# A change to a kernel

A Trainium2 kernel in raw Bass. Each change is traced through the code before it is run; then its result is given, and at the end why.

## The inputs

From the reference program:

~~~python
kernel_name = 'mk_seq_postln_d1_jaxref_r8_3d908b'
~~~

The reference program's inputs, by name, type and shape:

~~~text
L0_attn_x: float32 [4, 1024, 128]
L0_attn_ln_w: float32 [128]
L0_attn_ln_b: float32 [128]
L0_attn_W_in: float32 [128, 512]
L0_attn_conv_w: float32 [256, 1, 4]
L0_attn_conv_b: float32 [256]
L0_attn_W_xproj: float32 [256, 136]
L0_attn_W_dt: float32 [8, 256]
L0_attn_b_dt: float32 [256]
L0_attn_A_log: float32 [256, 64]
L0_attn_D: float32 [256]
L0_attn_W_out: float32 [256, 128]
L0_ffn_router_w: float32 [4, 128, 4]
L0_ffn_router_b: float32 [4, 4]
L0_ffn_ln_g: float32 [4, 4, 128]
L0_ffn_ln_b: float32 [4, 4, 128]
L0_ffn_w1: float32 [4, 4, 128, 512]
L0_ffn_b1: float32 [4, 4, 512]
L0_ffn_w2: float32 [4, 4, 512, 128]
L0_ffn_b2: float32 [4, 4, 128]
~~~

## The kernel

This version passes the check below. Parts that the changes do not touch are left out, as marked.

~~~python
from contextlib import ExitStack
import numpy as np
import concourse.bass as bass
from concourse import mybir
B, L, H = 4, 1024, 128
DI, N, R, KC = 256, 64, 8, 4
NL, E, F = 4, 4, 512
P = 128
HALVES = DI // P
BP = B // 2
TC = 128
NCH = BP * (L // TC)
DB = 128
NBLK = DI // DB
CB = 512 // TC
QD = 2 * CB
NQ = DB // QD
NP = DB // CB
PARTS = 3
RI = 16
ROWS = PARTS * 2 * RI
NRT = NP // RI
CPT = 4
SEG = TC + 1
TS = TC // 64
NT = NCH * TS
TT = 512
NIT = BP * (L // TT)
EPS = 1e-5
IBLK = 544
GT = 4
NG = NT // GT
SLOTS = NCH // BP + 1
def build(nc, x, vecs, chan, a_log, ident, sel, w_in, w_xproj, w_dt, w_out,
# ... lines 35 to 38 left out
    ALU = mybir.AluOpType
    ACT = mybir.ActivationFunctionType
    AX = mybir.AxisListType
    rows_d = nc.dram_tensor("rows_d", (NIT, 2, DI // 64, ROWS, CB, TT), bf16).ap()
    bc_d = nc.dram_tensor("bc_d", (NIT, 2, P, TT), fp32).ap()
    x1_d = nc.dram_tensor("x1_d", (NCH, P, TS, H), fp32).ap()
    u_d = nc.dram_tensor("u_d", (NIT, 2, DI, TT), fp32).ap()
    sz_d = nc.dram_tensor("sz_d", (NIT, 2, DI, TT), fp32).ap()
    ctx = ExitStack()
    with ctx:
        def sb(name, shape, dt=fp32):
            return ctx.enter_context(nc.sbuf_tensor(name, shape, dt))
        def sem(name):
            return ctx.enter_context(nc.semaphore(name))
        PS = ctx.enter_context(nc.psum_tensor("PS", [P, 8, 512], fp32))
# ... lines 54 to 68 left out
        ARENA = 36200
        arena = sb("arena", [P, ARENA])
        BEHIND = 11100
        with nc.sbuf_tensor("behind", [P, BEHIND], fp32) as behind:
# ... lines 73 to 75 left out
        at_, space, limit = [0], [arena], [ARENA]
        def shaped(v, shape):
            if len(shape) == 2:
                v = v.rearrange("p (a b) -> p a b", b=shape[1])
            elif len(shape) == 3:
                v = v.rearrange("p (a b c) -> p a b c", b=shape[1], c=shape[2])
            elif len(shape) == 4:
                v = v.rearrange("p (a b c d) -> p a b c d", b=shape[1], c=shape[2], d=shape[3])
            return v
        def carve(n):
            at_[0] += n
            assert at_[0] <= limit[0], at_[0]
            return space[0][:, at_[0] - n:at_[0]]
        def take(*shape):
            return shaped(carve(int(np.prod(shape))), shape)
        def take_bf16(*shape):
            return shaped(carve(int(np.prod(shape)) // 2).bitcast(bf16), shape)
        at_[0] = 0
        xt = take(2, 4, H)
        xn = take(2, 4, H)
# ... lines 96 to 100 left out
        dtr_s = take(2, TT)
        rest = take(2, 2, HALVES, TT)
        mag, one_p = rest[:, 0], rest[:, 1]
        slip = take(2, HALVES, TT)
        assert at_[0] >= DB * SEG
        part = [[take_bf16(2, HALVES, TT) for _ in range(PARTS)] for _ in range(2)]
        assert at_[0] <= 2 * DB * SEG
        lg = take(2, HALVES, TT)
        rl = take(2, HALVES, TT)
        dd = take(2, 2, HALVES, TT)
        bc_t = take(2, TT)
        win_s = take(4 * P)
# ... lines 113 to 116 left out
        rs_a = take(2, 4)
        at_[0] = 0
        hb = take(2, DB * SEG)
        usz = take(2, HALVES, 2, TC)
        xres = take(TS, H)
        G = take(HALVES, TS * P)
        ysb = take(TS, DI)
        xsum = take(TS, H)
        x1c = take(TS, H)
        st_m = take(TS, 6)
        mv_m = take(TS, 2)
        rs_m = take(TS)
        at_[0] = 0
        space[0], limit[0] = behind, BEHIND
        dA = take(2, QD * SEG)
        dB = take(2, QD * SEG)
        rows = take_bf16(2, 2 * NRT, 512)
        bc = take(2 * 2 * TC)
        sel_t = behind[:, at_[0]:at_[0] + RI * P]
        cd = take(TS * 4, IBLK)
        space[0], limit[0] = arena, ARENA
        at_[0] = 0
        w1_s = take(2, E, F)
        w1g = take(2, E, F)
        w1p = parts_w1[:].rearrange("p (l w e f) -> p l w e f", l=2, w=2, e=E)
        xhT = parts_xh[:].rearrange("p (g w t) -> p g w t", g=2, w=2)
        w2_s = take(2, E * GT, H)
        bias1 = take(2, E * GT)
        X = take(NT, H)
        X1 = take(NT, H)
        xTs = take(2, GT * P)
        xg = take(GT, P)
        xhs = take(GT, P)
        hT = take(2, GT, 512)
        lgt = take(GT, E)
        mx = take(GT)
        ex = take(GT, E)
        sm = take(GT)
        pr = take(GT, E)
        rank = take(GT, E)
        order = take(GT, E, E)
        selp = take(GT, E)
        comb = take(2, GT * E)
        csum = take(2, GT)
        combT = take(2, GT * P)
        st_f = take(GT, 6)
        mv_f = take(GT, 2)
        rs_f = take(GT)
        xo = take(2, GT, H)
        passed = sem("passed")
        a_var = sem("a_var")
        a_rs = sem("a_rs")
        p_var = sem("p_var")
        p_rs = sem("p_rs")
        f_var = sem("f_var")
        f_rs = sem("f_rs")
        o_var = sem("o_var")
        o_rs = sem("o_rs")
        weights = sem("weights")
        a_start = sem("a_start")
        zeroed = sem("zeroed")
        prepared = sem("prepared")
        a_x = [sem(f"a_x{i}") for i in range(2)]
        a_xn = sem("a_xn")
        a_tp = sem("a_tp")
# ... lines 182 to 197 left out
        a_ln = sem("a_ln")
        a_p1 = sem("a_p1")
        a_rest = sem("a_rest")
        a_p2 = sem("a_p2")
        a_p3 = sem("a_p3")
# ... lines 203 to 217 left out
        slot_ready = sem("slot_ready")
        carried = sem("carried")
        y_done = sem("y_done")
        evacuated = sem("evacuated")
        c_spread = sem("c_spread")
        bc_in = sem("bc_in")
        x1_out = sem("x1_out")
        x_in = sem("x_in")
        post_in = sem("post_in")
        post_t = sem("post_t")
# ... lines 228 to 230 left out
        p_link = sem("p_link")
        post_done = sem("post_done")
        f_g = sem("f_g")
        f_bp = sem("f_bp")
        f_bias = sem("f_bias")
        f_xT = sem("f_xT")
        f_xhT = sem("f_xhT")
        f_xTs = sem("f_xTs")
        f_xhTs = sem("f_xhTs")
        f_lg = sem("f_lg")
        f_link = sem("f_link")
        f_rt = sem("f_rt")
        f_cts = sem("f_cts")
        f_h = sem("f_h")
        f_gelu = sem("f_gelu")
        f_y = sem("f_y")
        f_yb = sem("f_yb")
        f_xg = sem("f_xg")
        f_xhu = sem("f_xhu")
        f_upper = sem("f_upper")
        f_wp = sem("f_wp")
        f_xn = sem("f_xn")
        f_lm = sem("f_lm")
        f_cw = sem("f_cw")
        f_ct = sem("f_ct")
        f_cs = sem("f_cs")
        f_x0 = sem("f_x0")
        f_sum = sem("f_sum")
        f_fin = sem("f_fin")
        f_fl = sem("f_fl")
        rows_in = [sem(f"rows_in{i}") for i in range(2)]
        f_w = [sem(f"f_w{i}") for i in range(2)]
        f_out = [sem(f"f_out{i}") for i in range(2)]
        CARRY0, Y0, EV0, POST0, FIN0, DU0, X0, LG0, XH0 = NBLK, 2, 2, 1, 1, 1, 16, 1, 1
        A_STORES = 2 * (2 + 1)
        ROW_STORES = 2 * PARTS * 2
        F_LOADS = 16 * (E + 2)
        FS0, FY0 = NG * E, 2 * NG * E
        P_LINKS = 3
        HIDDEN = (0, 1, 6)
        LEAD = 0
        P_SUM, SUM_PARTS, P_EVACUATE = 4, 24, 30
        P_TURN, Q_GATE, P_PROJECT, Q_STATS, P_STORE = 1, 2, 11, 6, 22
        block = ctx.enter_context(nc.Block())
        def run_layers(eng, begin, step):
            def layer(at_layer, following):
                step(at_layer, 0, 0, None, True)
                with eng.Fori(0, NG // 2 - 1) as g2:
                    for gp in range(2):
                        step(at_layer, g2 * 2 + gp + 1, 1 - gp, None, True)
                step(at_layer, NG - 1, 1, following, following is not None)
            begin((0, 0, 0))
            layer((0, 0, 0), (1, 0, 1))
            with eng.Fori(1, NL // 2) as l2:
                layer((l2 * 2 - 1, l2 - 1, 1), (l2 * 2, l2, 0))
                layer((l2 * 2, l2, 0), (l2 * 2 + 1, l2, 1))
            layer((NL - 1, NL // 2 - 1, 1), None)
        def apart(eng):
            eng.sem_inc(passed, 1)
        def tokens(v, m, s):
            pair, c = m // (NCH // BP), m % (NCH // BP)
            return v[bass.ds(pair * 2, 2), bass.ds(c * TC + s * 64, 64), :].rearrange("b t h -> t b h")
        def load_bc(eng, m):
            for b in range(2):
                eng.dma_start(bc[N * b:N * b + N, bass.ds(m % 2 * 2 * TC, 2 * TC)].rearrange("n (i t) -> n i t", t=TC),
                              bc_d[m // CPT, b, :, bass.ds(m % CPT * TC, TC)].rearrange("(i n) t -> n i t", n=N)
                              ).then_inc(bc_in, 16)
        def load_rows(eng, m, kk):
            for v in range(2):
                for g in range(NRT):
                    eng.dma_start(rows[0:ROWS, kk, v * NRT + g, :].rearrange("r (j t) -> r j t", t=TC),
                                  rows_d[m // CPT, v, kk * NRT + g, :, :, bass.ds(m % CPT * TC, TC)]
                                  ).then_inc(rows_in[kk], 16)
        def seg(v):
            return v.rearrange("p (c s) -> p c s", s=SEG)
        def run_blocks(eng, emit, tail):
            emit(0, 0, 0, 0)
            for kk in range(1, NBLK):
                emit(0, kk, 1, 0)
            with eng.Fori(1, NCH) as m:
                for kk in range(NBLK):
                    emit(m, kk, 1, int(kk == 1))
            tail(NCH - 1)
        @block.sync
        def _(sp):
            for dst, src in ((ident_s[:], ident), (sel_t[0:ROWS, :], sel), (vecs_s[:], vecs),
# ... lines 317 to 320 left out
                             (b1_s[:], b1)):
                sp.dma_start(dst, src).then_inc(weights, 16)
            def load_x(pair, half, bb):
                sp.dma_start(xt[:, bb], x[bass.ds(pair * 2 + bb, 1), half * TT:(half + 1) * TT, :]
                             .rearrange("b (s p) h -> p (b s) h", p=P)).then_inc(a_x[bb], 16)
            for bb in range(2):
                load_x(0, 0, bb)
            with sp.Fori(0, BP) as bp:
                for half in range(2):
# ... lines 330 to 345 left out
                    for bb in range(2):
                        sp.wait_ge(a_p3, 2 * it + bb + 3)
                        apart(sp)
                        for w in range(PARTS):
                            for gl in range(2):
                                r0 = w * 2 * RI + bb * RI
                                sp.dma_start(
                                    rows_d[it].rearrange("v (gh gl) r j t -> gl r j (v gh) t", gl=2)
                                    [gl, r0:r0 + RI].rearrange("i j q t -> (i j) q t"),
                                    part[bb][w][64 * gl:64 * gl + 64].rearrange("p v h t -> p (v h) t")
                                    ).then_inc(a_rows, 16)
            for bb in range(2):
# ... lines 358 to 362 left out
            def emit(m, kk, before, post):
                blk = m * NBLK + kk
                if before:
                    sp.wait_ge(du_ready, (blk - 1) * NP + DU0)
                    apart(sp)
                    if kk == 0:
                        sp.wait_ge(bc_in, 32 * m)
                        apart(sp)
                        load_bc(sp, m)
                    load_rows(sp, m, kk)
                if kk == 1:
                    sp.wait_ge(post_done, m + POST0)
                    apart(sp)
                    for i, dram in enumerate((u_d, sz_d)):
                        for h in range(HALVES):
                            sp.dma_start(usz[:, i, h, :, :], dram[m // CPT, :, h * P:(h + 1) * P,
                                                                  bass.ds(m % CPT * TC, TC)]
                                         .rearrange("b p t -> p b t")).then_inc(post_in, 16)
                    for s in range(TS):
                        sp.dma_start(xres[:, s, :], tokens(x, m, s)).then_inc(post_in, 16)
            run_blocks(sp, emit, lambda m: None)
            sp.wait_ge(carried, NCH * NBLK + CARRY0)
            sp.wait_ge(x1_out, 16 * NCH + X0)
            for dst in (X, X1):
                sp.dma_start(dst.rearrange("p (m s) h -> p m (s h)", s=TS),
                             x1_d.rearrange("m p s h -> p m (s h)")).then_inc(x_in, 16)
            sp.wait_ge(post_done, NCH + POST0)
            with sp.Fori(0, NL // 2) as l2:
                for lp in range(2):
                    l = l2 * 2 + lp
                    sp.wait_ge(f_y, NG * E * (l + 1))
                    sp.dma_start(w1_s[:, lp],
                                 w1[l].rearrange("e h f -> h e f")).then_inc(f_w[lp], 16)
                    for e in range(E):
                        sp.dma_start(w2_s[:, lp, e * GT:(e + 1) * GT], w2[l, e].rearrange("(c p) h -> p c h", p=P)
                                     ).then_inc(f_w[lp], 16)
                    sp.dma_start(b2_s[:, lp], b2[l]).then_inc(f_w[lp], 16)
            with sp.Fori(0, NG // 2) as g2:
                for gp in range(2):
                    g = g2 * 2 + gp
                    sp.wait_ge(f_fin, g + 1 + FIN0)
                    apart(sp)
                    for s in range(GT):
                        sp.dma_start(tokens(out, g * (GT // TS) + s // TS, s % TS), xo[:, gp, s, :]
                                     ).then_inc(f_out[gp], 16)
            sp.wait_ge(f_out[0], 8 * NT + 64)
            sp.wait_ge(f_out[1], 8 * NT + 64)
        @block.gpsimd
        def _(pool):
            nc.gpsimd.memset(xi[:, :, :, 0:KC - 1], 0.0).then_inc(a_pad, 1)
            nc.gpsimd.memset(carry[:], 0.0).then_inc(zeroed, 1)
            nc.gpsimd.memset(neg_half[:], -0.5).then_inc(zeroed, 1)
            nc.gpsimd.memset(euler[:], float(np.e)).then_inc(zeroed, 1)
            pool.wait_ge(zeroed, 3)
            def rsqrt(rs, asked, answered, count):
                pool.wait_ge(asked, count)
                nc.gpsimd.tensor_tensor(rs, rs, neg_half[:, 0:rs.shape[-1]], ALU.pow).then_inc(answered, 1)
                pool.wait_ge(answered, count)
                apart(pool)
            nc.gpsimd.memset(dA, 0.0).then_inc(prepared, 1)
            pool.wait_ge(prepared, 3)
            nc.gpsimd.memset(cd, 0.0).then_inc(zeroed, 1)
            pool.wait_ge(zeroed, 4)
            pool.sem_inc(a_stored, 16)
            pool.sem_inc(a_rows, 16)
            pool.sem_inc(a_p3, 2)
            pool.sem_inc(carried, CARRY0)
            pool.sem_inc(y_done, Y0)
            pool.sem_inc(evacuated, EV0)
            pool.sem_inc(post_done, POST0)
            pool.sem_inc(du_ready, DU0)
            pool.sem_inc(x1_out, X0)
            pool.sem_inc(post_t, 1)
            pool.sem_inc(f_lg, LG0)
            pool.sem_inc(f_xhT, XH0)
            pool.sem_inc(f_y, FY0)
            pool.sem_inc(f_gelu, 3)
            pool.sem_inc(f_fin, FIN0)
            pool.sem_inc(f_out[0], 64)
            pool.sem_inc(f_out[1], 64)
            with pool.Fori(0, BP) as bp:
                for half in range(2):
                    it = bp * 2 + half
                    for bb in range(2):
                        rsqrt(rs_a[:, bb], a_var, a_rs, 2 * it + bb + 1)
                    for bb in range(2):
                        pool.wait_ge(a_p1, 2 * it + bb + 1)
                        nc.gpsimd.tensor_tensor(rest[:, bb], dd[:, bb], part[bb][0], ALU.subtract).then_inc(a_rest, 1)
                    for bb in range(2):
                        pool.wait_ge(a_p2, 2 * it + bb + 1)
                        nc.gpsimd.tensor_tensor(part[bb][2], rest[:, bb], part[bb][1], ALU.subtract).then_inc(a_p3, 1)
            pool.wait_ge(a_p3, 2 * NIT + 2)
            pool.wait_ge(a_end, 4)
            def emit(m, kk, before, post):
                blk = m * NBLK + kk
                if kk == 1:
                    pool.wait_ge(y_done, blk - 1 + Y0)
                    pool.wait_ge(bc_in, 32 * (m + 1))
                    pool.wait_ge(carried, blk + CARRY0)
                    for b in range(2):
                        dst = cd[64 * b:64 * b + 64].rearrange("p g (i s) -> p g i s", s=34)[:, :, :, b]
                        src = bc[64 * b:64 * b + 64, bass.ds(m % 2 * 2 * TC + TC, TC)].rearrange(
                            "p (g i) -> p g i", i=16)
                        nc.gpsimd.tensor_copy(dst, src).then_inc(c_spread, 1)
                    pool.wait_ge(c_spread, 2 * m + 2)
                pool.wait_ge(carried, blk - NBLK + 1 + CARRY0)
                slot = m % (NCH // BP)
                for q in range(NQ):
                    if before or q > 1:
                        pool.wait_ge(scan_done, blk * NQ + q - 1)
                    nc.gpsimd.tensor_copy(seg(dB[:, q % 2])[:, :, 0],
                                          carry[:, slot, kk * DB + q * QD:kk * DB + (q + 1) * QD]
                                          ).then_inc(slot_ready, 1)
                    if post and q == Q_STATS + 2:
                        rsqrt(rs_m, p_var, p_rs, m)
                pool.wait_ge(scan_done, blk * NQ + NQ)
                nc.gpsimd.tensor_copy(carry[:, slot + 1, kk * DB:(kk + 1) * DB],
                                      seg(hb[:, kk])[:, :, TC]).then_inc(carried, 1)
            run_blocks(pool, emit, lambda m: rsqrt(rs_m, p_var, p_rs, m + 1))
            def stage_exp(n):
                pool.wait_ge(f_lg, n + 1 + LG0)
                nc.gpsimd.tensor_tensor(ex, euler[:].unsqueeze(2).broadcast_to([P, GT, E]), lgt, ALU.pow
                                        ).then_inc(f_rt, 1)
            def prepare(l, pair, lp):
                pool.wait_ge(f_w[lp], F_LOADS * (pair + 1))
                pool.wait_ge(f_y, NG * E * (l + 1))
                for e in range(E):
                    nc.gpsimd.tensor_tensor(w1g[:, lp, e], w1_s[:, lp, e],
                                            g_s[:, bass.ds(l * E + e, 1)].broadcast_to([P, F]), ALU.mult
                                            ).then_inc(f_g, 1)
            def begin(first_layer):
                prepare(*first_layer)
                rsqrt(rs_f, f_var, f_rs, 1)
                stage_exp(0)
            def step(layer, g, gp, new, more):
                n = layer[0] * NG + g
                if more:
                    rsqrt(rs_f, f_var, f_rs, n + 2)
                if new:
                    prepare(*new)
                if more:
                    stage_exp(n + 1)
            run_layers(pool, begin, step)
            with pool.Fori(0, NG) as g:
                rsqrt(rs_f, o_var, o_rs, g + 1)
        @block.scalar
        def _(act):
            act.wait_ge(weights, 16 * 14)
            nc.scalar.activation(A_s[:], A_s[:], ACT.Exp).then_inc(a_start, 1)
            with act.Fori(0, BP) as bp:
                for half in range(2):
                    it = bp * 2 + half
                    for bb in range(2):
                        act.wait_ge(a_tp, 2 * it + bb + 1)
                        nc.scalar.activation(xnT[:, bb], PS[:, 4 * bb + 3, :], ACT.Identity, bias=vecs_s[:, 1:2],
                                             scale=vecs_s[:, 0:1]).then_inc(a_xnT, 1)
                    for bb in range(2):
                        act.wait_ge(a_xip, 2 * it + bb + 1)
                        nc.scalar.activation(xi[:, bb, :, KC - 1:], PS[:, 4 * bb:4 * bb + 2, :], ACT.Identity
                                             ).then_inc(a_xi, 1)
# ... lines 523 to 549 left out
                    for bb in range(2):
                        act.wait_ge(a_du, 2 * it + bb + 1)
                        nc.scalar.activation(part[bb][0], dd[:, bb], ACT.Identity).then_inc(a_p1, 1)
                    for bb in range(2):
                        act.wait_ge(a_rest, 2 * it + bb + 1)
                        nc.scalar.activation(part[bb][1], rest[:, bb], ACT.Identity).then_inc(a_p2, 1)
            load_bc(act, 0)
            load_rows(act, 0, 0)
# ... lines 558 to 560 left out
            def evacuate(m, kk):
                act.wait_ge(y_done, m * NBLK + kk + 1 + Y0)
                if kk == 0:
                    act.wait_ge(post_t, m + 1)
                nc.scalar.activation(ysb[:, :, kk * DB:(kk + 1) * DB],
                                     PS[:, 4 + kk, 0:TS * DB].rearrange("p (s d) -> p s d", d=DB),
                                     ACT.Identity).then_inc(evacuated, 1)
            def store_x1(m):
                act.wait_ge(post_done, m + 1 + POST0)
                act.dma_start(x1_d[m], x1c).then_inc(x1_out, 16)
            def emit(m, kk, before, post):
                blk = m * NBLK + kk
# ... lines 573 to 588 left out
            def tail(m):
                evacuate(m, NBLK - 1)
                store_x1(m)
            run_blocks(act, emit, tail)
            def step(layer, g, gp, new, more):
                l, pair, lp = layer
                n = l * NG + g
                if isinstance(g, int) and g == 0:
                    act.wait_ge(f_bias, l + 1)
                for e in range(E):
                    act.wait_ge(f_y, FY0 + E * n + e - 1)
                    for c in range(GT):
                        act.wait_ge(f_h, E * GT * n + GT * e + c + 1)
                        nc.scalar.activation(hT[:, e % 2, c], PS[:, HIDDEN[(GT * e + c) % 3], :], ACT.Gelu,
                                             bias=bias1[:, lp, e * GT + c:e * GT + c + 1]
                                             ).then_inc(f_gelu, 1)
            run_layers(act, lambda first_layer: None, step)
        @block.tensor
        def _(pe):
# ... lines 608 to 645 left out
            pe.sem_inc(a_end, 1)
            def sum_states(m, kk, part):
                if part == 0:
                    blk = m * NBLK + kk
# ... lines 650 to 659 left out
                if part == SUM_PARTS - 1:
                    last.then_inc(y_done, 1)
            def turn(m):
                pe.wait_ge(evacuated, (m + 1) * NBLK + EV0)
                for h in range(HALVES):
                    for s in range(TS):
                        last = nc.tensor.transpose(PS[:, 6, (h * TS + s) * P:(h * TS + s + 1) * P],
                                                   ysb[:, s, h * P:(h + 1) * P], ident_s[:])
                last.then_inc(post_t, 1)
            def project(m):
                pe.wait_ge(g_done, m + 1)
                for s in range(TS):
                    for h in range(HALVES):
                        last = nc.tensor.matmul(PS[:, 7, s * P:(s + 1) * P], G[:, h, s * P:(s + 1) * P],
                                                wout_s[:, h], start=(h == 0), stop=(h == 1))
                last.then_inc(out_ready, 1)
            def spread_delta(blk, kk, p, reused):
                if reused:
                    pe.wait_ge(exp_done, blk * NP + p - 1)
                i, g = p % RI, p // RI
                nc.tensor.matmul(PS[:, p % 2, :], selb[:, i * P:(i + 1) * P], rows[0:ROWS, kk, g, :],
                                 start=True, stop=True).then_inc(arg_ready, 1)
            def spread_du(blk, kk, p, reused):
                if reused:
                    pe.wait_ge(mult_done, blk * NP + p - 1)
                i, g = p % RI, p // RI
                nc.tensor.matmul(PS[:, 2 + p % 2, :], selb[:, i * P:(i + 1) * P], rows[0:ROWS, kk, NRT + g, :],
                                 start=True, stop=True).then_inc(du_ready, 1)
# ... lines 688 to 702 left out
            def tail(m):
                for p in range(NP - LEAD, NP):
                    spread_du(m * NBLK + NBLK - 1, NBLK - 1, p, 1)
                for part in range(SUM_PARTS):
                    sum_states(m, NBLK - 1, part)
                turn(m)
                project(m)
            run_blocks(pe, emit, tail)
            def stage_xt(n):
                pe.wait_ge(f_xg, n + 1)
                pe.wait_ge(f_lg, n + LG0)
                for s in range(GT):
                    last = nc.tensor.transpose(PS[:, 4, s * P:(s + 1) * P], xg[:, s], ident_s[:])
                last.then_inc(f_xT, 1)
            def stage_xh(n):
                pe.wait_ge(f_xn, n + 1)
                for s in range(GT):
                    last = nc.tensor.transpose(PS[:, 5, s * P:(s + 1) * P], xhs[:, s], ident_s[:])
                last.then_inc(f_xhT, 1)
            def stage_route(n, l, gp):
                pe.wait_ge(f_xTs, n + 1)
                for s in range(GT):
                    last = nc.tensor.matmul(PS[:, 4, s * E:(s + 1) * E], xTs[:, gp, s * P:(s + 1) * P],
                                            rw_s[:, bass.ds(l * E, E)], start=True, stop=True)
                last.then_inc(f_lm, 1)
            def stage_ct(n, gp):
                pe.wait_ge(f_cw, n + 1)
                for s in range(GT):
                    last = nc.tensor.transpose(PS[0:E, 5, s * P:(s + 1) * P], comb[:, gp, s * E:(s + 1) * E],
                                               ident_s[:])
                last.then_inc(f_ct, 1)
            def stage_b2(n, lp, gp):
                pe.wait_ge(f_cts, n + 1)
                for s in range(GT):
                    last = nc.tensor.matmul(PS[:, 7, s * P:(s + 1) * P], combT[0:E, gp, s * P:(s + 1) * P],
                                            b2_s[0:E, lp], start=True, stop=True)
                last.then_inc(f_yb, 1)
            def bias_of_offset(l, pair, lp):
                pe.wait_ge(f_w[lp], F_LOADS * (pair + 1))
                for ec in range(E * GT):
                    e, c = ec // GT, ec % GT
                    last = nc.tensor.matmul(PS[:, 4, ec:ec + 1], w1_s[:, lp, e, c * P:(c + 1) * P],
                                            lb_s[:, bass.ds(l * E + e, 1)], start=True, stop=True)
                last.then_inc(f_bp, 1)
                pe.wait_ge(f_bias, l + 1)
            def first(n, lp, gp, e):
                for c in range(GT):
                    i = E * GT * n + GT * e + c
                    pe.wait_ge(f_gelu, i + (3 if e == c == 0 else 1))
                    for part_w, part_x in ((0, 0), (0, 1), (1, 0)):
                        last = nc.tensor.matmul(PS[:, HIDDEN[(GT * e + c) % 3], :],
                                                w1p[:, lp, part_w, e, c * P:(c + 1) * P],
                                                xhT[:, gp, part_x],
                                                start=(part_w + part_x == 0), stop=(part_w == 1))
                    last.then_inc(f_h, 1)
            def second(n, lp, e):
                pe.wait_ge(f_gelu, E * GT * n + GT * e + GT + 3)
                pe.wait_ge(f_sum, FS0 + E * n + e - 1)
                for s in range(GT):
                    for c in range(GT):
                        last = nc.tensor.matmul(PS[:, 2 + e % 2, s * P:(s + 1) * P], hT[:, e % 2, c, s * P:(s + 1) * P],
                                                w2_s[:, lp, e * GT + c], start=(c == 0), stop=(c == GT - 1))
                last.then_inc(f_y, 1)
            def begin(first_layer):
                pe.wait_ge(f_lg, LG0)
                bias_of_offset(*first_layer)
                stage_xt(0)
                stage_xh(0)
                stage_route(0, 0, 0)
                stage_ct(0, 0)
                stage_b2(0, 0, 0)
                pe.wait_ge(f_xhTs, 1)
            def step(layer, g, gp, new, more):
                l, pair, lp = layer
                n = l * NG + g
# ... lines 778 to 804 left out
        def _(dve):
            def moments(link, links, src, st, mv, rs, tiles, asked):
                for s in range(tiles):
                    last = nc.vector.bn_stats(st[:, s, :], src(s))
                last.then_inc(link, 1)
                dve.wait_ge(link, links + 1)
                apart(dve)
                for s in range(tiles):
                    last = nc.vector.bn_aggr(mv[:, s, :], st[:, s, :])
                last.then_inc(link, 1)
                dve.wait_ge(link, links + 2)
                nc.vector.tensor_scalar(rs, mv[:, :, 1], EPS, None, ALU.add).then_inc(asked, 1)
            def scaled(src, mv, rs, dst, tiles):
                for s in range(tiles):
                    last = nc.vector.tensor_scalar(dst(s), src(s), mv[:, s, 0:1], rs[:, s:s + 1],
                                                   ALU.subtract, ALU.mult)
                return last
            def normalise(link, links, src, st, mv, rs, dst, tiles, asked, answered, count):
                moments(link, links, src, st, mv, rs, tiles, asked)
                dve.wait_ge(answered, count)
                return scaled(src, mv, rs, dst, tiles)
# ... lines 826 to 830 left out
            with dve.Fori(0, BP) as bp:
                for half in range(2):
# ... lines 833 to 837 left out
                    for bb in range(2):
                        dve.wait_ge(a_rs, 2 * it + bb + 1)
                        scaled(lambda s: xt[:, bb, s], mv_a[:, bb], rs_a[:, bb], lambda s: xn[:, bb, s], 4
                               ).then_inc(a_xn, 1)
                    for bb in range(2):
                        dve.wait_ge(a_xi, 2 * it + bb + 1)
                        for t in range(KC):
                            for h in range(HALVES):
# ... lines 846 to 849 left out
                                else:
                                    last = nc.vector.scalar_tensor_tensor(conv[:, bb, h], xi[:, bb, h, t:t + TT], tap,
                                                                          conv[:, bb, h], ALU.mult, ALU.add)
                            if t < KC - 1:
                                last.then_inc(a_tap, 1)
# ... lines 855 to 866 left out
                    for bb in range(2):
                        dve.wait_ge(a_mag, 4 * it + 1 + bb)
                        for h in range(HALVES):
                            last = nc.vector.tensor_scalar(rl[:, bb, h], PS[:, 4 * bb + 2 + h, :],
                                                           chan_s[:, h, KC + 1:KC + 2], 0.0, ALU.add, ALU.max)
                        last.then_inc(a_rl, 1)
                    for bb in range(2):
                        dve.wait_ge(a_mag, 4 * it + 3 + bb)
                        nc.vector.tensor_scalar(one_p[:, bb], mag[:, bb], 1.0, None, ALU.add).then_inc(a_onep, 1)
                    for bb in range(2):
                        dve.wait_ge(a_onep, 2 * it + bb + 1)
                        nc.vector.scalar_tensor_tensor(slip[:, bb], one_p[:, bb], 1.0, mag[:, bb], ALU.subtract,
                                                       ALU.subtract).then_inc(a_slip, 1)
                    for bb in range(2):
                        dve.wait_ge(a_ln, 2 * it + bb + 1)
                        dve.wait_ge(a_slip, 2 * it + bb + 1)
                        nc.vector.tensor_tensor(lg[:, bb], lg[:, bb], slip[:, bb], ALU.subtract).then_inc(a_exact, 1)
                    for bb in range(2):
                        dve.wait_ge(a_exact, 2 * it + bb + 1)
                        dve.wait_ge(a_rl, 2 * it + bb + 1)
                        nc.vector.tensor_tensor(dd[:, bb, 0], lg[:, bb], rl[:, bb], ALU.add).then_inc(a_delta, 1)
                    for bb in range(2):
                        dve.wait_ge(a_delta, 2 * it + bb + 1)
                        nc.vector.tensor_tensor(dd[:, bb, 1], dd[:, bb, 0], u_s[:, bb], ALU.mult).then_inc(a_du, 1)
            dve.wait_ge(a_du, 2 * NIT)
            dve.sem_inc(a_end, 1)
            dve.wait_ge(a_p3, 2 * NIT + 2)
            dve.wait_ge(a_end, 4)
            def gate(m):
                dve.wait_ge(post_in, 96 * m + 96)
                dve.wait_ge(post_t, m + 2)
                tok = lambda v: v.rearrange("p b (s t) -> p s t b", s=TS)
                flat = lambda v: v.rearrange("p (s t b) -> p s t b", s=TS, b=2)
                for h in range(HALVES):
                    last = nc.vector.scalar_tensor_tensor(flat(G[:, h]), tok(usz[:, 0, h]),
                                                          chan_s[:, h, KC + 2:KC + 3],
                                                          flat(PS[:, 6, h * TS * P:(h + 1) * TS * P]),
                                                          ALU.mult, ALU.add)
                last.then_inc(g_link, 1)
                dve.wait_ge(g_link, m + 1)
# ... lines 907 to 909 left out
            def chunk_stats(m):
                dve.wait_ge(out_ready, m + 1)
                nc.vector.scalar_tensor_tensor(xsum, xres, 2.0,
                                               PS[:, 7, 0:TS * H].rearrange("p (s h) -> p s h", h=H),
                                               ALU.mult, ALU.add).then_inc(p_link, 1)
                dve.wait_ge(p_link, m * P_LINKS + 1)
                moments(p_link, m * P_LINKS + 1, lambda s: xsum[:, s], st_m, mv_m, rs_m, TS, p_var)
            def chunk_norm(m):
                dve.wait_ge(x1_out, 16 * m + X0)
                dve.wait_ge(p_rs, m + 1)
                scaled(lambda s: xsum[:, s], mv_m, rs_m, lambda s: x1c[:, s], TS).then_inc(post_done, 1)
            def emit(m, kk, before, post):
                blk = m * NBLK + kk
                dve.wait_ge(bc_in, 32 * (m + 1))
                Bc = bc[:, bass.ds(m % 2 * 2 * TC, TC)].unsqueeze(1).broadcast_to([P, CB, TC])
                def times_b(q, r):
                    if before or q > 1:
                        dve.wait_ge(scan_done, blk * NQ + q - 1)
                    dve.wait_ge(du_ready, blk * NP + 2 * q + r + 1 + DU0)
                    nc.vector.tensor_tensor(seg(dB[:, q % 2])[:, r * CB:(r + 1) * CB, 1:],
                                            PS[:, 2 + r, :].rearrange("p (c t) -> p c t", c=CB), Bc,
                                            ALU.mult).then_inc(mult_done, 1)
                times_b(0, 0)
                for q in range(NQ):
# ... lines 934 to 938 left out
                    dve.wait_ge(slot_ready, blk * NQ + q + 1)
                    if q == 0 and kk == 1 and isinstance(m, int):
                        dve.wait_ge(a_rows, NIT * 16 * ROW_STORES + 16)
                    if q == 0:
                        dve.wait_ge(y_done, blk - 1 + Y0)
                        dve.wait_ge(carried, blk - 1 + CARRY0)
                    nc.vector.tensor_tensor_scan(hb[:, kk, q * QD * SEG:(q + 1) * QD * SEG], dA[:, q % 2],
                                                 dB[:, q % 2], 0.0, ALU.mult, ALU.add).then_inc(scan_done, 1)
                    if post and q == Q_GATE:
                        gate(m - 1)
                    if post and q == Q_STATS:
                        chunk_stats(m - 1)
                    if post and q == Q_STATS + 1:
                        chunk_norm(m - 1)
            def tail(m):
                gate(m)
                chunk_stats(m)
                chunk_norm(m)
            run_blocks(dve, emit, tail)
            dve.wait_ge(carried, NCH * NBLK + CARRY0)
            dve.wait_ge(post_done, NCH + POST0)
            dve.wait_ge(f_w[0], F_LOADS)
            nc.vector.memset(order, 0.0).then_inc(f_sum, FS0)
            dve.wait_ge(f_sum, FS0)
            dve.wait_ge(x_in, 32)
            F_LINKS = 12
            def at(v, g, s):
                return v[:, bass.ds(g * GT + s, 1), :].rearrange("p a h -> p (a h)")
            def stage_norm(n, g):
                dve.wait_ge(f_sum, E * n + E)
                dve.wait_ge(f_xhT, n + XH0)
                nc.vector.tensor_copy(xg, X[:, bass.ds(g * GT, GT), :]).then_inc(f_xg, 1)
                normalise(f_link, n * F_LINKS, lambda s: at(X, g, s), st_f, mv_f, rs_f, lambda s: xhs[:, s], GT,
                          f_var, f_rs, n + 1).then_inc(f_xn, 1)
            def stage_xt(n, gp):
                dve.wait_ge(f_xT, n + 1)
                nc.vector.tensor_copy(xTs[:, gp], PS[:, 4, :]).then_inc(f_xTs, 1)
            def each(v):
                return v.unsqueeze(2).broadcast_to([P, GT, E])
            def stage_scores(n, l):
                dve.wait_ge(f_lm, n + 1)
                nc.vector.tensor_tensor(lgt, PS[:, 4, 0:GT * E].rearrange("p (s e) -> p s e", e=E),
                                        rb_s[:, bass.ds(l * E, E)].unsqueeze(1).broadcast_to([P, GT, E]),
                                        ALU.add).then_inc(f_link, 1)
                dve.wait_ge(f_link, n * F_LINKS + 3)
                nc.vector.reduce_max(mx, lgt, AX.X).then_inc(f_link, 1)
                dve.wait_ge(f_link, n * F_LINKS + 4)
                nc.vector.tensor_tensor(lgt, lgt, each(mx), ALU.subtract).then_inc(f_lg, 1)
            def stage_router(n, gp):
                dve.wait_ge(f_rt, n + 1)
# ... lines 989 to 1016 left out
            def stage_cts(n, gp):
                dve.wait_ge(f_ct, n + 1)
                nc.vector.tensor_copy(combT[0:E, gp], PS[0:E, 5, :]).then_inc(f_cts, 1)
            def start_sum(n, g, gp):
                dve.wait_ge(f_yb, n + 1)
                dve.wait_ge(f_cs, n + 1)
                for s in range(GT):
                    last = nc.vector.scalar_tensor_tensor(at(X, g, s), at(X, g, s), csum[:, gp, s:s + 1],
                                                          PS[:, 7, s * P:(s + 1) * P], ALU.mult, ALU.add)
                last.then_inc(f_x0, 1)
            def add_expert(n, g, gp, e):
                dve.wait_ge(f_y, FY0 + E * n + e + 1)
                dve.wait_ge(f_x0, n + 1)
                dve.wait_ge(f_sum, FS0 + E * n + e)
                for s in range(GT):
                    last = nc.vector.scalar_tensor_tensor(at(X, g, s), PS[:, 2 + e % 2, s * P:(s + 1) * P],
                                                          comb[:, gp, s * E + e:s * E + e + 1], at(X, g, s),
                                                          ALU.mult, ALU.add)
                last.then_inc(f_sum, 1)
            def split_xh(n, gp):
                dve.wait_ge(f_xhT, n + 1 + XH0)
                nc.vector.tensor_copy(xhT[:, gp, 0], PS[:, 5, :]).then_inc(f_xhu, 1)
                dve.wait_ge(f_xhu, n + 1)
                nc.vector.tensor_tensor(xhT[:, gp, 1], PS[:, 5, :], xhT[:, gp, 0].bitcast(fp32), ALU.subtract).then_inc(f_xhTs, 1)
            def split_w1(l, lp):
                for e in range(E):
                    dve.wait_ge(f_g, E * l + e + 1)
                    nc.vector.tensor_copy(w1p[:, lp, 0, e], w1g[:, lp, e]).then_inc(f_upper, 1)
                for e in range(E):
                    dve.wait_ge(f_upper, E * l + e + 1)
                    nc.vector.tensor_tensor(w1p[:, lp, 1, e], w1g[:, lp, e], w1p[:, lp, 0, e].bitcast(fp32), ALU.subtract
                                            ).then_inc(f_wp, 1)
            def add_bias(l, lp):
                dve.wait_ge(f_bp, l + 1)
                nc.vector.tensor_tensor(bias1[:, lp], PS[:, 4, 0:E * GT], b1_s[:, bass.ds(l * E * GT, E * GT)],
                                        ALU.add).then_inc(f_bias, 1)
            def begin(first_layer):
                add_bias(0, 0)
                stage_norm(0, 0)
                stage_xt(0, 0)
                split_xh(0, 0)
                stage_scores(0, 0)
                stage_router(0, 0)
                stage_cts(0, 0)
                split_w1(0, 0)
            def step(layer, g, gp, new, more):
                l, pair, lp = layer
                n = l * NG + g
                next_l, _, next_lp = new or layer
                if new:
                    add_bias(next_l, next_lp)
                if more:
                    stage_norm(n + 1, 0 if new else g + 1)
                start_sum(n, g, gp)
                if more:
                    stage_xt(n + 1, 1 - gp)
                add_expert(n, g, gp, 0)
                if more:
                    split_xh(n + 1, 1 - gp)
                    stage_scores(n + 1, next_l)
                add_expert(n, g, gp, 1)
                if more:
                    stage_router(n + 1, 1 - gp)
                add_expert(n, g, gp, 2)
                if more:
                    stage_cts(n + 1, 1 - gp)
                if new:
                    split_w1(next_l, next_lp)
                add_expert(n, g, gp, 3)
            run_layers(dve, begin, step)
            O_LINKS = 3
            with dve.Fori(0, NG // 2) as g2:
                for gp in range(2):
                    g = g2 * 2 + gp
                    dve.wait_ge(f_sum, FS0 + NG * NL * E)
                    dve.wait_ge(f_fin, g + FIN0)
                    tiles = lambda v: v[:, bass.ds(g * GT, GT), :]
                    nc.vector.tensor_tensor(xhs, tiles(X), tiles(X1), ALU.add).then_inc(f_fl, 1)
                    dve.wait_ge(f_fl, g * O_LINKS + 1)
                    dve.wait_ge(f_out[gp], 64 * g2 + 64)
                    normalise(f_fl, g * O_LINKS + 1, lambda s: xhs[:, s], st_f, mv_f, rs_f, lambda s: xo[:, gp, s], GT,
                              o_var, o_rs, g + 1).then_inc(f_fin, 1)
_INS = ["x", "vecs", "chan", "a_log", "ident", "sel", "w_in", "w_xproj", "w_dt", "w_out",
        "router_w", "router_b", "ln_g", "ln_b", "w1", "b1", "w2", "b2"]
def kernel(L0_attn_x, L0_attn_ln_w, L0_attn_ln_b, L0_attn_W_in, L0_attn_conv_w, L0_attn_conv_b, L0_attn_W_xproj,
           L0_attn_W_dt, L0_attn_b_dt, L0_attn_A_log, L0_attn_D, L0_attn_W_out, L0_ffn_router_w, L0_ffn_router_b,
           L0_ffn_ln_g, L0_ffn_ln_b, L0_ffn_w1, L0_ffn_b1, L0_ffn_w2, L0_ffn_b2):
    import concourse.bacc as bacc
    from concourse.bass_utils import run_bass_kernel_spmd
    f = lambda v: np.asarray(v)
    halves = lambda v: f(v).reshape(HALVES, P).T[:, :, None]
    sel = np.zeros((PARTS, 2, RI, RI, 2, N), np.float32)
    for b in range(2):
        for i in range(RI):
            sel[:, b, i, i, b, :] = 1.0
    data = {
        "x": f(L0_attn_x),
        "vecs": np.stack([f(L0_attn_ln_w), f(L0_attn_ln_b)], 1),
        "chan": np.concatenate([f(L0_attn_conv_w).reshape(HALVES, P, KC).transpose(1, 0, 2), halves(L0_attn_conv_b),
                                halves(L0_attn_b_dt), halves(L0_attn_D)], 2),
        "a_log": np.concatenate([f(L0_attn_A_log).T] * 2, 0),
        "ident": np.eye(P, dtype=np.float32),
        "sel": sel.reshape(ROWS, RI * P),
        "w_in": f(L0_attn_W_in), "w_xproj": f(L0_attn_W_xproj), "w_dt": f(L0_attn_W_dt), "w_out": f(L0_attn_W_out),
        "router_w": f(L0_ffn_router_w).transpose(1, 0, 2).reshape(H, NL * E),
        "router_b": np.concatenate([f(L0_ffn_router_b).reshape(1, NL * E)] * P, 0),
        "ln_g": f(L0_ffn_ln_g).reshape(NL * E, H).T,
        "ln_b": f(L0_ffn_ln_b).reshape(NL * E, H).T,
        "w1": f(L0_ffn_w1),
        "b1": f(L0_ffn_b1).reshape(NL * E * GT, P).T,
        "w2": f(L0_ffn_w2),
        "b2": f(L0_ffn_b2),
    }
    nc = bacc.Bacc("TRN2", target_bir_lowering=False, num_devices=1)
    arrays, args = {}, []
    for name in _INS:
        a = np.ascontiguousarray(data[name])
        arrays[f"in_{name}"] = a
        args.append(nc.dram_tensor(f"in_{name}", a.shape, mybir.dt.from_np(a.dtype), kind="ExternalInput").ap())
    out = nc.dram_tensor("out_dram", (B, L, H), mybir.dt.float32, kind="ExternalOutput").ap()
    build(nc, *args, out)
    r = run_bass_kernel_spmd(nc, [arrays], core_ids=[0])
    return r.results[0]["out_dram"]
~~~

## The check

Each version is built for the chip and then run in the instruction-level simulator with its race detector on. The run must end, and the outputs must be finite and agree with the reference within bounds. A version can fail by a data race, a semaphore race, a deadlock, NaN or inf, wrong values, a read of memory that it has not written, or a refusal by the build. The simulator fills memory that was never written with NaN and refuses most reads of bytes that still belong to an earlier tile.

## Change 1, to the kernel above

~~~diff
--- before.py
+++ after.py
@@ -143,6 +143,7 @@
         w2_s = take(2, E * GT, H)
         bias1 = take(2, E * GT)
         X = take(NT, H)
+        assert at_[0] <= DB * SEG
         X1 = take(NT, H)
         xTs = take(2, GT * P)
         xg = take(GT, P)
@@ -163,6 +164,11 @@
         mv_f = take(GT, 2)
         rs_f = take(GT)
         xo = take(2, GT, H)
+        xsum_o = take(GT, H)
+        st_o = take(GT, 6)
+        mv_o = take(GT, 2)
+        rs_o = take(GT)
+        assert at_[0] <= 2 * DB * SEG
         passed = sem("passed")
         a_var = sem("a_var")
         a_rs = sem("a_rs")
@@ -246,6 +252,7 @@
         f_y = sem("f_y")
         f_yb = sem("f_yb")
         f_xg = sem("f_xg")
+        f_last = sem("f_last")
         f_xhu = sem("f_xhu")
         f_upper = sem("f_upper")
         f_wp = sem("f_wp")
@@ -381,12 +388,12 @@
                     for s in range(TS):
                         sp.dma_start(xres[:, s, :], tokens(x, m, s)).then_inc(post_in, 16)
             run_blocks(sp, emit, lambda m: None)
-            sp.wait_ge(carried, NCH * NBLK + CARRY0)
-            sp.wait_ge(x1_out, 16 * NCH + X0)
-            for dst in (X, X1):
-                sp.dma_start(dst.rearrange("p (m s) h -> p m (s h)", s=TS),
-                             x1_d.rearrange("m p s h -> p m (s h)")).then_inc(x_in, 16)
-            sp.wait_ge(post_done, NCH + POST0)
+            sp.wait_ge(y_done, NCH * NBLK - 1 + Y0)
+            sp.wait_ge(carried, NCH * NBLK - 1 + CARRY0)
+            sp.wait_ge(x1_out, 16 * (NCH - 1) + X0)
+            chunks = lambda v, lo, hi: v.rearrange("p (m s) h -> p m (s h)", s=TS)[:, lo:hi]
+            stored = lambda lo, hi: x1_d[lo:hi].rearrange("m p s h -> p m (s h)")
+            sp.dma_start(chunks(X, 0, NCH - 1), stored(0, NCH - 1)).then_inc(x_in, 16)
             with sp.Fori(0, NL // 2) as l2:
                 for lp in range(2):
                     l = l2 * 2 + lp
@@ -397,6 +404,7 @@
                         sp.dma_start(w2_s[:, lp, e * GT:(e + 1) * GT], w2[l, e].rearrange("(c p) h -> p c h", p=P)
                                      ).then_inc(f_w[lp], 16)
                     sp.dma_start(b2_s[:, lp], b2[l]).then_inc(f_w[lp], 16)
+            sp.dma_start(chunks(X1, 0, NCH), stored(0, NCH)).then_inc(x_in, 16)
             with sp.Fori(0, NG // 2) as g2:
                 for gp in range(2):
                     g = g2 * 2 + gp
@@ -960,7 +968,9 @@
             dve.wait_ge(f_w[0], F_LOADS)
             nc.vector.memset(order, 0.0).then_inc(f_sum, FS0)
             dve.wait_ge(f_sum, FS0)
-            dve.wait_ge(x_in, 32)
+            dve.wait_ge(x_in, 16)
+            nc.vector.tensor_copy(X[:, NT - TS:], x1c).then_inc(f_last, 1)
+            dve.wait_ge(f_last, 1)
             F_LINKS = 12
             def at(v, g, s):
                 return v[:, bass.ds(g * GT + s, 1), :].rearrange("p a h -> p (a h)")
~~~

### Trace

1. The diff, hunk by hunk.
 - `assert at_[0] <= DB * SEG` after `X`: a layout check only.
 - `xsum_o`, `st_o`, `mv_o`, `rs_o` are carved after `xo`, with a second assert.
 - A new semaphore, `f_last`.
 - SP, end of the scan: the waits on `carried`, `x1_out` and `post_done` are replaced by waits on `y_done`, `carried` and `x1_out`, the last two at lower counts. One DMA loads `X` for chunks 0 to 14 from `x1_d`.
 - SP, after the weight loop: one DMA loads `X1` for chunks 0 to 15 and increments `x_in`.
 - DVE, before the layers: `x_in` is waited to 16 instead of 32, then `X[:, NT - TS:]` is copied from `x1c` with `f_last`.

2. Layout. NCH = 2*8 = 16, TS = 2, NT = 32, NG = 8, DB*SEG = 128*129 = 16512 words. `w1_s` is 0..4096, `w1g` 4096..8192, `w2_s` 8192..12288, `bias1` to 12320, `X` 12320..16416. The first assert holds (16416 <= 16512). `X1` is 16416..20512. Adding the rest: `xTs` 21536, `xg` 22048, `xhs` 22560, `hT` 24608, the small router tiles to 24800, `combT` 25824, the statistics 25860, `xo` 26884, then 512 + 24 + 8 + 4 gives 27432. This is below 33024, so the second assert holds. The four new tiles have no printed reader or writer, so they cannot fault.

3. Does the early `X` load hit live scan state? `hb[:, 0]` is 0..16512 and `hb[:, 1]` is 16512..33024. The last use of `hb[:, 0]` is block 30 (m = 15, kk = 0). `sp.wait_ge(y_done, NCH * NBLK - 1 + Y0)` is 31 + 2. That is the preset plus blocks 0..30, so the PE sums of block 30 are finished. The body of `sum_states` is partly left out, but its closing increment is printed. `sp.wait_ge(carried, 31 + CARRY0)` covers the Pool copy out of `hb[:, 0]` in block 30. Block 31 scans into `hb[:, 1]` only. `X` and the weights lie wholly below 16512, so both loads are clear.

4. Are chunks 0..14 of `x1_d` in DRAM by then? Each `store_x1` adds 16, with a preset of 16, and SP waits for 16*15 + 16 = 256. Could store 15's early increments stand in for store 14's? `chunk_norm(15)` first waits `x1_out` for 16*15 + 16, and store 15 waits for the `post_done` that follows it. Store 15 therefore starts only after 256 is reached by stores 0..14, and the wait has one meaning.

5. The removed `post_done` wait: which consumers of `f_w` leaned on it? Pool's `prepare` writes `w1g`, inside `hb[:, 0]`; it inherits SP's waits through `f_w`. On PE, `bias_of_offset` writes PSUM bank 4, which ACT reads in `evacuate`. PE has already passed `turn(15)`, which waits `evacuated` for 16*2 + 2 = 34, so all ACT reads of bank 4 are finished. Banks 6 and 7 are not touched by `bias_of_offset`. On DVE, `carried` at 34 and `post_done` at 17 still stand before the first FFN write. The removal closes for these.

6. Weight loop on SP. `f_y` is preset to 64. Layers 0 and 1 wait 32 and 64, already met. Layer 2 waits 96, layer 3 waits 128, met after layers 0 and 1 have added 64. Two weight buffers alternate, so no cycle appears here. The `X1` DMA is issued next, during layer 2, and `hb[:, 1]`, which `X1` partly covers, has been dead since the scan: DVE waited `carried` 34, and `post_t` before `gate(15)` follows the last PE sum.

7. The DVE copy. `X[:, NT - TS:]` is [128, 2, 128] and `x1c` is [128, 2, 128], both fp32 in SBUF, a legal copy. `x1c` is written by `chunk_norm(15)`, whose `post_done` DVE awaits at 16 + 1 = 17. ACT's store 15 may still be reading `x1c`, but two reads do not conflict. The destination is tiles 30 and 31; the `X` DMA writes tiles 0..29. `f_last` is incremented once and awaited at 1 before the first read of `X`. `x_in` at 16 can be met only by the `X` DMA, since the `X1` DMA is issued after `f_y` 128, which needs DVE past this wait. This part is sound.

8. The `X1` DMA source: `stored(0, NCH)` reads `x1_d[15]`, written by ACT's `act.dma_start(x1_d[m], x1c).then_inc(x1_out, 16)` with m = 15. Does anything order that store before the load? Its completion takes `x1_out` to 16*16 + 16 = 272. The old SP wait was exactly `16 * NCH + X0` = 272; the new one is 256. Remaining printed waits on `x1_out` are SP's 256 and `chunk_norm` with at most 16*15 + 16 = 256. No wait on 272 is left in the printed lines. SP's `f_y` 128 shows that PE finished two layers; it depends on DVE seeing `post_done` 17, an event before store 15 is issued, and not on the store's arrival. The Trainium skill's DMA page says that a DMA reading what an earlier one wrote needs a wait on the earlier one's completion semaphore, and that the same engine or queue does not order them. This is an unordered DRAM write and read.

9. The `X1` DMA destination: who waits for it? Its increment takes `x_in` from 16 to 32. The old `dve.wait_ge(x_in, 32)` is now 16. The reader is `nc.vector.tensor_tensor(xhs, tiles(X), tiles(X1), ALU.add)`. For g = 0 its waits are `f_sum` at FS0 + 128 and `f_fin` at 0 + 1, which is the Pool preset. Neither depends on the `X1` DMA. Could `f_w[1]` for layer 3 order it? Those are earlier DMAs of the same queue, and the same page gives no completion order among them. SP's waits on `f_fin` come after issue and say nothing of landing. The middle trip g = 4 waits `f_out[0]` at 64*2 + 64, raised by SP output stores issued after the `X1` DMA, but that is too late for the read at g = 0. This is a second race, in SBUF.

10. Could unseen lines close either one? Parts of PE `step`, ACT `emit` and `stage_router` are left out, and the diff changes none of them. The printed DVE tail, the reader itself, shows its own waits in full. The removed 272 and 32 were the waits belonging to exactly these transfers.

11. Weighing. Timing would probably deliver right values, since the `X1` load is issued about two layers before use and store 15 even earlier before that. A race detector looks for ordering, however. First met is the `x1_d[15]` load in step 8, and then the `X1` read in step 9; both hold on every schedule. No deadlock, uninitialised read by program order or layout refusal was found. The forecast is a failure by data race.

Verdict before the run: it fails with a data race (chance of passing: 4 in 100).

### Result

The version failed with a data race.

~~~text
RaceCondition: Single-core race (core 0)
READ(x1_d) without proper synchronization with prior op WRITE(x1_d) that updates x1_out to 272, but this READ only waited on x1_out >= 256. Both are SDMA packets (numbered per (queue, engine) ring, over the whole run, in the order their producers registered them): prior is packets on HWDGE queue of Activation (qActDynamicHW) engines 0,1,2,3,4,5,6,7,8,9,10,11,12,13,14,15 (#21 on engine 0); current is packets on HWDGE queue of SP (qSPDynamicHW) engines 0,1,2,3,4,5,6,7,8,9,10,11,12,13,14,15 (#371 on engine 0): different DMA queues, and nothing but a waited semaphore orders packets across queues.  [cut]
Prior Instruction I-2563 : ACT DMACopy wait:S[post_done]>=17 out=[dt.float32@x1_d_set+491520:[[256, 128], [1, 256]]] in=[dt.float32@arena_set+35584:[[36200, 128], [1, 256]]] queue=qActDynamicHW mode=Copy oob_is_err=True cce_op=AluOpType.bypass single_packet=False ant_dge_precooked=True  update:S[x1_out]+=16
Current Instruction I-559 :  SP DMACopy out=[dt.float32@arena_set+16416:[[36200, 128], [256, 16], [1, 256]]] in=[dt.float32@x1_d_set:[[256, 128], [32768, 16], [1, 256]]] queue=qSPDynamicHW mode=Copy oob_is_err=True cce_op=AluOpType.bypass single_packet=False ant_dge_precooked=True  update:S[x_in]+=16
~~~

## Trying a fix

Step 8 holds: the prior write is ACT's store of chunk 15 (`x1_out` to 272), the current read SP's 16-chunk `X1` load, behind only 256. That load needs its own 272 wait. Step 9's missing DVE wait for `x_in` at 32 is mended too.

~~~diff
--- before.py
+++ after.py
@@ -405,4 +405,5 @@
                                      ).then_inc(f_w[lp], 16)
                     sp.dma_start(b2_s[:, lp], b2[l]).then_inc(f_w[lp], 16)
+            sp.wait_ge(x1_out, 16 * NCH + X0)
             sp.dma_start(chunks(X1, 0, NCH), stored(0, NCH)).then_inc(x_in, 16)
             with sp.Fori(0, NG // 2) as g2:
@@ -1095,4 +1096,5 @@
                 add_expert(n, g, gp, 3)
             run_layers(dve, begin, step)
+            dve.wait_ge(x_in, 32)
             O_LINKS = 3
             with dve.Fori(0, NG // 2) as g2:
~~~

All sixteen stores now land before SP reads `x1_d`, and both loads land before DVE reads `X1`. Store 15 needs nothing from the layers, and the `X1` load nothing from the final DVE loop, so neither wait closes a cycle. The early `x_in` wait stays unambiguous, since the second increment follows `f_y` at 128. The early `X` load remains early. What remains is a fault resting on left-out lines, which seems unlikely. Chance of passing: 93 in 100.

The patched version passed the check.

The pass bears out the cause and shows no further fault in the simulator; the patched version was not run on a chip. It cures both faults and keeps the early `X` load and the `x1c` copy. The sentence above that all sixteen stores land before SP reads `x1_d` holds for the `X1` load only: the early `X` load reads chunks 0 to 14 behind the wait at 256, which covers the first fifteen stores. All it gives up is issuing the `X1` load before store 15 lands. The DVE wait on `x_in` at 32 rests on the code: no run tested that line alone. No other printed place needs mending.

## Why change 1 failed

A DMA that reads what another DMA wrote must be issued only once that write is known complete, here by a wait for the full count of the writer's completion semaphore; different queues order nothing. The Trainium skill's DMA page says so. Before the change, one SP wait at `16 * NCH + X0` stood ahead of both loads, and DVE's wait for both completions stood ahead of every read of `X1`.

On a chip nothing guarantees that the store has landed. The load is issued only after two expert layers, so stale bytes look unlikely. No chip run shows either.

The trace in hindsight. Step 2 miscounts one tile: `hT = take(2, GT, 512)` is 4096 words, not 2048, so `hT` ends at 26656 and the last new tile at 29480, not 27432. Both asserts still hold, since 29480 is below 33024, and the verdict does not rest on it. Step 8 decided the run. The message's arena offset 16416 also confirms step 2's place for `X1`.

Step 9's second fault, the read of `X1` with no wait on `x_in` at 32, was never reported by a run, because the first race ended the only failing one. The code supports it, and the patched version has the wait.

Step 3 relied on `sum_states`, partly left out, for the meaning of `y_done`. The patched version keeps the early `X` load and the copy from `x1c` unchanged, so its pass supports steps 3 and 7, in the simulator only.

To carry over. When one wait served several DMA loads and is lowered for an early partial load, recount for each later load the semaphore value that its whole source range needs, and check that its reader still waits for its arrival.
